# A change to a kernel

A Trainium2 kernel in raw Bass. Each change is traced through the code before it is run; then its result is given, and at the end why.

## The inputs

From the reference program:

~~~python
kernel_name = 'mk_perceiver_d4_seqx_r4_e7b688'
~~~

The reference program's inputs, by name, type and shape:

~~~text
x: float32 [32, 32, 256]
ctx_1024: float32 [32, 257, 256]
mask_BxS2_ff1: float32 [32, 257]
L0_xattn_wq: float32 [256, 256]
L0_xattn_wk: float32 [256, 256]
L0_xattn_wv: float32 [256, 256]
L0_xattn_ln_gamma: float32 [256]
L0_xattn_ln_beta: float32 [256]
L0_xattn_dense_w: float32 [256, 256]
L0_xattn_dense_b: float32 [256]
L0_attn_W_Q: float32 [256, 256]
L0_attn_W_K: float32 [256, 256]
L0_attn_W_V: float32 [256, 256]
L0_attn_W_O: float32 [256, 256]
L0_ffn_scale: float32 [256]
L0_ffn_centroids: float32 [8, 256]
L0_ffn_up_w: float32 [8, 256, 1024]
L0_ffn_down_w: float32 [8, 512, 256]
L1_xattn_ln_g: float32 [256]
L1_xattn_ln_b: float32 [256]
L1_xattn_cln_g: float32 [256]
L1_xattn_cln_b: float32 [256]
L1_xattn_Wq: float32 [256, 1024]
L1_xattn_Wkv: float32 [256, 128]
L1_xattn_Wo: float32 [1024, 256]
L1_xattn_Wff1: float32 [256, 2048]
L1_xattn_Wff2: float32 [1024, 256]
L1_attn_W_attn: float32 [1536, 256]
L1_attn_W_proj: float32 [256, 1024]
L1_ffn_gate_w: float32 [8, 256]
L1_ffn_gate_b: float32 [8]
L1_ffn_w1: float32 [8, 256, 1024]
L1_ffn_b1: float32 [8, 1024]
L1_ffn_w3: float32 [8, 256, 1024]
L1_ffn_b3: float32 [8, 1024]
L1_ffn_w2: float32 [8, 512, 256]
L1_ffn_b2: float32 [8, 256]
L1_ffn_sw1: float32 [256, 1024]
L1_ffn_sb1: float32 [1024]
L1_ffn_sw3: float32 [256, 1024]
L1_ffn_sb3: float32 [1024]
L1_ffn_sw2: float32 [512, 256]
L1_ffn_sb2: float32 [256]
L2_xattn_Wq: float32 [256, 256]
L2_xattn_bq: float32 [256]
L2_xattn_Wk: float32 [256, 256]
L2_xattn_bk: float32 [256]
L2_xattn_Wv: float32 [256, 256]
L2_xattn_bv: float32 [256]
L2_xattn_Wo: float32 [256, 256]
L2_xattn_bo: float32 [256]
L2_attn_w_q: float32 [256, 256]
L2_attn_w_k: float32 [256, 64]
L2_attn_w_v: float32 [256, 64]
L2_attn_w_o: float32 [256, 256]
L2_ffn_gate_w: float32 [8, 256]
L2_ffn_expert_w: float32 [8, 256, 256]
L3_xattn_Wq: float32 [256, 512]
L3_xattn_Wkv: float32 [256, 1024]
L3_xattn_Wout: float32 [512, 256]
L3_xattn_gm: float32 [256]
L3_xattn_bm: float32 [256]
L3_xattn_gl: float32 [256]
L3_xattn_bl: float32 [256]
L3_attn_Wq: float32 [256, 256]
L3_attn_Wk: float32 [256, 256]
L3_attn_Wv: float32 [256, 256]
L3_attn_gq: float32 [16]
L3_attn_gk: float32 [16]
L3_attn_Wo: float32 [256, 256]
L3_attn_bo: float32 [256]
L3_attn_ln_w: float32 [256]
L3_attn_ln_b: float32 [256]
L3_ffn_Wg: float32 [256, 6]
L3_ffn_bg: float32 [6]
L3_ffn_W1: float32 [6, 256, 512]
L3_ffn_b1: float32 [6, 512]
L3_ffn_W2: float32 [6, 512, 256]
L3_ffn_b2: float32 [6, 256]
~~~

## The kernel

This version passes the check below. Parts that the changes do not touch are left out, as marked.

~~~python
from contextlib import ExitStack
import concourse.bass as bass
import numpy as np
from concourse import mybir
F32 = mybir.dt.float32
ALU = mybir.AluOpType
ACT = mybir.ActivationFunctionType
AX = mybir.AxisListType
P = 128
B, S, D = 32, 32, 256
CTX = 257
NT = B * S // P
C = D // P
TB = P // S
# ... lines 15 to 24 left out
        self.X = self.sb("X", [P, NT, D])
# ... lines 26 to 31 left out
        self.before = self.consts[:, 2 * P:2 * P + NT * NT].rearrange("p (a b) -> p a b", b=NT)
# ... lines 33 to 36 left out
        self.dve_step = Steps(self, "dve_step")
# ... lines 38 to 45 left out
        self.PS = es.enter_context(nc.psum_tensor("PS", [P, 8, 512], F32))
# ... lines 47 to 53 left out
        self.norm = Norm(self)
# ... lines 55 to 78 left out
        self.mem, self.at = core.weights[layer % 2], after_slots(layer)
    def take(self, *shape):
        n = 1
        for s in shape:
            n *= s
        out = self.mem[:, self.at:self.at + n]
        self.at += n
        assert self.at <= self.mem.shape[1], self.at
        if len(shape) == 2:
            out = out.rearrange("p (a b) -> p a b", b=shape[1])
        elif len(shape) == 3:
            out = out.rearrange("p (a b c) -> p a b c", b=shape[1], c=shape[2])
        return out
def load_weights(core, sp, layer):
    w, mem = core.dram[f"pack{layer}"], core.weights[layer % 2]
    at = after_slots(layer)
# ... lines 95 to 117 left out
        self.core = core
# ... lines 119 to 165 left out
    def take(self, dve, written, tiles):
        c, nc = self.core, self.core.nc
        if written is not None:
            c.dve_step(dve, written)
        for t in tiles:
            done = nc.vector.bn_stats(c.stats[:, t, :], c.X[:, t, :])
        c.dve_step(dve, done)
        for t in tiles:
            nc.vector.bn_aggr(c.moments[:, t, :], c.stats[:, t, :])
        self.taken = True
# ... lines 176 to 196 left out
        self.core = core
# ... lines 198 to 206 left out
        for half in range(2):
# ... lines 208 to 225 left out
        for half in range(2):
# ... lines 227 to 238 left out
        for half in range(2):
# ... lines 240 to 248 left out
    def ready(self, eng, key, half=1):
# ... lines 250 to 256 left out
    def __init__(self, core, es, name, kind, scale, kv_heads=16):
        self.core, self.name, self.kind, self.scale = core, name, kind, scale
# ... lines 259 to 272 left out
        self.qk_copied, self.v_copied = sem("qk_copied"), sem("v_copied")
# ... lines 274 to 278 left out
        self.probsT_done, self.out_done, self.inverted, self.normed = sem("probsT_done"), sem("out_done"), sem("inverted"), sem("rows_normed")
        self.out_copied, self.proj_done, self.added = sem("out_copied"), sem("proj_done"), sem("added")
    def project(self, pe, xT, xT_v, wqk, wv, tiles):
        nc, PS = self.core.nc, self.core.PS
        for t in tiles:
            if t >= 2:
                pe.wait_ge(self.qk_copied, t - 1)
            for c in range(C):
                last = nc.tensor.matmul(PS[:, 4 + t % 2, 0:self.width], xT[:, c, t * P:(t + 1) * P], wqk[:, c, :], start=(c == 0), stop=(c == 1))
            last.then_inc(self.qk_done, 1)
            if t >= 2:
                pe.wait_ge(self.v_copied, t - 1)
            for c in range(C):
                last = nc.tensor.matmul(PS[:, 6 + t % 2, 0:16 * self.kv_heads], xT_v[:, c, t * P:(t + 1) * P], wv[:, c, :], start=(c == 0), stop=(c == 1))
            last.then_inc(self.v_done, 1)
    def turn_tensor(self, pe, half):
        nc, PS = self.core.nc, self.core.PS
# ... lines 296 to 313 left out
        nc, PS = self.core.nc, self.core.PS
# ... lines 315 to 322 left out
        nc, PS = self.core.nc, self.core.PS
# ... lines 324 to 328 left out
        nc, PS = self.core.nc, self.core.PS
# ... lines 330 to 350 left out
    def values(self, t):
        rows = self.V[:, t, :].rearrange("p (h d) -> p h d", d=16)
        return rows if self.kv_heads == 16 else bcast(rows, 2, 16 // self.kv_heads)
# ... lines 354 to 367 left out
    def out_bank(self, t):
        return self.core.PS[:, 4 + t % 2, 0:16 * 17].rearrange("p (n d) -> p n d", d=17)
    def attend_tensor(self, pe, wo):
        nc, PS, HT = self.core.nc, self.core.PS, self.core.HT
# ... lines 372 to 381 left out
        def weigh(t):
            pe.wait_ge(self.probsT_done, t + 1)
            pe.wait_ge(self.blocks_done, t + 1)
            if self.shared_blocks:
                pe.wait_ge(self.last_block_done, t + 1)
            if t >= 2:
                pe.wait_ge(self.normed, t - 1)
            for n in range(4):
                out = PS[:, 4 + t % 2, 0:16 * 17].rearrange("p (c b e d) -> p c b e d", c=C, b=TB, e=2)[:, n // 2, :, n % 2, :]
                for g in range(4):
                    last = nc.tensor.matmul(out[32 * g:32 * (g + 1)], self.probsT[t % 2][:, 4 * n + g, :],
                                            self.blocks[t % 3][:, 4 * n + g].rearrange("p b d -> p (b d)"), start=True, stop=True)
            last.then_inc(self.out_done, 1)
# ... lines 395 to 415 left out
        nc, PS = self.core.nc, self.core.PS
# ... lines 417 to 485 left out
        nc, PS, X = self.core.nc, self.core.PS, self.core.X
# ... lines 487 to 534 left out
class Rotation:
    def __init__(self, core, es, at, pairs, cos, sin, rows_ready):
        self.core, self.at, self.pairs, self.rows_ready = core, at, pairs, rows_ready
# ... lines 538 to 541 left out
        for k, half in enumerate(self.pairs(self.at.raw[:, t, :])):
# ... lines 543 to 555 left out
    def combine(self, dve, t):
        nc, at = self.core.nc, self.at
# ... lines 558 to 560 left out
        if at.kv_heads == 16:
            first, second = self.pairs(at.QK[:, t, :])
# ... lines 563 to 566 left out
        first, second = self.pairs(at.Q[:, t, :])
        nc.vector.tensor_tensor(first, cosines[:, 0, 0:16], sines[:, 1, 0:16], ALU.subtract)
        nc.vector.tensor_tensor(second, cosines[:, 1, 0:16], sines[:, 0, 0:16], ALU.add)
        first, second = (half.rearrange("p (k r) d -> p k r d", r=each) for half in self.pairs(at.K[:, t, :]))
# ... lines 571 to 576 left out
class Places:
    def __init__(self, core, es, name, experts, choices):
        self.core, self.E, self.K, self.T = core, experts, choices, choices * NT + experts - 1
        E, T = self.E, self.T
        sb = lambda x, shape, dt=F32: es.enter_context(core.nc.sbuf_tensor(f"{name}_{x}", shape, dt))
        self.ones = sb("ones", [P, P])
        self.tile_counts, self.before = sb("tile_counts", [P, NT, E]), sb("before", [P, NT, E])
        self.pairs = sb("pairs", [P, NT, E, NT])
        self.count, self.tiles, self.start = sb("count", [P, E]), sb("tiles", [P, E]), sb("start", [P, E])
# ... lines 586 to 589 left out
        self.counted, self.done = core.sem(f"{name}_counted"), core.sem(f"{name}_weights_placed")
# ... lines 591 to 601 left out
        nc, PS, n = self.core.nc, self.core.PS, NT * self.E
# ... lines 603 to 607 left out
        nc, PS, E = self.core.nc, self.core.PS, self.E
# ... lines 609 to 621 left out
        earlier = self.pairs[:, 1, :, 0:E]
# ... lines 623 to 652 left out
    def mark_columns(self, dve, columns):
# ... lines 654 to 661 left out
        for k in range(K):
            tiles = slice(k * NT, (k + 1) * NT)
# ... lines 664 to 669 left out
        nc, PS, N = self.core.nc, self.core.PS, self.K * NT
# ... lines 671 to 675 left out
        nc, PS, T, K = self.core.nc, self.core.PS, self.T, self.K
# ... lines 677 to 692 left out
class SortedExperts:
    def __init__(self, core, es, name, layer, kind, choices, shared=False):
        self.core, self.name, self.kind, self.layer = core, name, kind, layer
        self.E, self.K, self.S = EXPERTS[layer][0] - shared, choices, NT * shared
# ... lines 697 to 708 left out
        self.hidden, self.side = ring("hidden", [P, 4, P]), ring("side", [P, 4, P])
# ... lines 710 to 723 left out
        self.hidden_done, self.down_done, self.out_copied = sem("hidden_done"), sem("down_done"), sem("out_copied")
# ... lines 725 to 735 left out
        out, at = {}, 0
# ... lines 737 to 748 left out
    def over(self, eng, first, turn, last, steps=0):
# ... lines 750 to 767 left out
    def load(self, sp, rows, rows_done):
        S, T, places, dram = self.S, self.T, self.places, self.core.dram
        up_dram, down_dram = (dram[f"experts{self.layer}_{x}"].rearrange("e p n -> (e p) n") for x in ("up", "down"))
        for half in range(2):
            tiles = slice(4 * half, 4 * half + 4)
# ... lines 773 to 798 left out
        nc, S, T, places = self.core.nc, self.S, self.T, self.places
        at = bass.IndirectOffsetOnAxis
# ... lines 801 to 821 left out
        nc, PS, S, U = self.core.nc, self.core.PS, self.S, self.units
# ... lines 823 to 876 left out
        nc, PS = self.core.nc, self.core.PS
# ... lines 878 to 888 left out
    def scalar(self, act, between=lambda n: None):
        nc, PS, S = self.core.nc, self.core.PS, self.S
# ... lines 891 to 896 left out
        def turn(q, j, shared):
# ... lines 898 to 911 left out
            else:
                for u in range(2):
                    act.wait_ge(self.up_done, 2 * n + (u + 1))
                    at_least(act, (self.gate_done, self.hidden_done)[u], n)
                    for m in range(4):
                        nc.scalar.activation(self.side[u][:, m, :], PS[:, 2 * u, m * P:(m + 1) * P], ACT.Identity,
                                             bias=w["b1"][:, 4 * u + m:4 * u + m + 1]).then_inc(self.side_done, 1)
# ... lines 919 to 925 left out
    def vector(self, dve, between=lambda n: None, final=False):
        nc, PS, X, S, step = self.core.nc, self.core.PS, self.core.X, self.S, self.core.dve_step
# ... lines 928 to 973 left out
        for g in range(NT // 2):
            x, tiles = X[:, 2 * g:2 * g + 2, :], (2 * g, 2 * g + 1)
# ... lines 976 to 995 left out
    nc, PS, n = core.nc, core.PS, wg.shape[2]
# ... lines 997 to 1000 left out
    for half in range(2):
# ... lines 1002 to 1007 left out
def over_batches(eng, first, turn, last, enter=None, leave=None):
# ... lines 1009 to 1023 left out
        self.core = core
# ... lines 1025 to 1114 left out
def l0_cross(core, load_next):
    nc, PS, norm, dve_step, act_step = core.nc, core.PS, core.norm, core.dve_step, core.act_step
    R = 32
    PAIRS = P // R
# ... lines 1119 to 1131 left out
    with ExitStack() as es:
# ... lines 1133 to 1165 left out
        out_done, out_std = core.sem("l0x_out_done"), core.sem("l0x_out_std")
# ... lines 1167 to 1216 left out
        def _(pe):
# ... lines 1218 to 1310 left out
            def bias(bank):
                nc.tensor.matmul(PS[:, bank, :].rearrange("p (t d) -> p t d", d=D), core.ident, bcast(dense_b, 1, 2), start=True, stop=False)
            def project(pair, bank):
                for n in range(2):
                    t = 2 * pair + n
                    for c in range(C):
                        last = nc.tensor.matmul(PS[:, bank, n * D:(n + 1) * D], core.HT[:, c, t * P:(t + 1) * P], dense[:, c, :],
                                                start=False, stop=(n == 1 and c == 1))
                last.then_inc(out_done, 1)
# ... lines 1320 to 1376 left out
        def _(act):
# ... lines 1378 to 1393 left out
            def values(b):
                j = b % 2
                act.wait_ge(scale_ready, b + 1)
                if b >= 3:
                    act.wait_ge(kv_done, b - 2)
                for half in range(2):
                    last = nc.scalar.activation(vr[b % 3][:, half, :, 0:R], PS[:, 2 * j + 1, half * D:(half + 1) * D].rearrange("p (m d) -> p m d", d=R),
                                                ACT.Copy, scale=rstd[j][:, 2 * half + 1:2 * half + 2])
                last.then_inc(v_ready, 1)
# ... lines 1403 to 1484 left out
        def _(dve):
# ... lines 1486 to 1496 left out
            def keep(b):
                dve.wait_ge(kv_done, b + 1)
                A, tmp = PS[:, 4 + b % 2, 0:C * RW].rearrange("p (c r) -> p c r", c=C), kv_tmp[b % 2]
                first = nc.vector.tensor_tensor(tmp[:].rearrange("p c (m d) -> p c m d", d=R), bcast(A[:, :, 0:R], 2, PAIRS),
# ... lines 1501 to 1553 left out
            def add_out(pair, bank):
                both = slice(2 * pair, 2 * pair + 2)
                dve.wait_ge(out_std, pair + 1)
                dve_step(dve, nc.vector.reciprocal(orstd[:, both], ostd[:, both]))
                for n in range(2):
                    t = 2 * pair + n
                    last = nc.vector.scalar_tensor_tensor(core.H[:, t, :], PS[:, bank, n * D:(n + 1) * D], orstd[:, t:t + 1], gamma, ALU.mult, ALU.mult)
                dve_step(dve, last)
                return nc.vector.tensor_tensor(core.X[:, both, :], core.H[:, both, :], core.X[:, both, :], ALU.add)
# ... lines 1563 to 1621 left out
def l0_self(core, load_next):
    nc, norm, flip, dve_step = core.nc, core.norm, core.flip, core.dve_step
    w = core.arena(1)
    wqk, wv, wo = w.take(C, 2 * D), w.take(C, D), w.take(C, D)
    cos, sin, causal, side_of, batch_of = w.take(8), w.take(8), w.take(2 * S), w.take(2), w.take(TB)
    with ExitStack() as es:
        at = SelfAttention(core, es, "l0a", "softmax", 16.0 ** -0.5)
# ... lines 1629 to 1675 left out
def l0_feed_forward(core, load_next):
    nc, PS, norm, flip, dve_step = core.nc, core.PS, core.norm, core.flip, core.dve_step
    E = EXPERTS[2][0]
    w = core.arena(2)
    cent, scale, number = w.take(C, E), w.take(D), w.take(E)
    with ExitStack() as es:
# ... lines 1682 to 1716 left out
        def _(act):
# ... lines 1718 to 1722 left out
            nc.scalar.activation(size[:], size[:], ACT.Sqrt, bias=core.eps6, scale=1.0 / D).then_inc(rooted, 1)
# ... lines 1724 to 1760 left out
def l1_cross(core, load_next):
    nc, PS, norm, flip, dve_step, cn = core.nc, core.PS, core.norm, core.flip, core.dve_step, core.ctx_norm
    HB = 8
    DH = 64
    KEYS = 2 * P
    w = core.arena(3)
    wq, wkv, wo = w.take(C, HB * P), w.take(C, 2 * DH), w.take(HB, D)
    ff1, ff2 = w.take(C, 2 * HB * P), w.take(HB, D)
    ln_g, ln_b, cln_g, cln_b = w.take(C), w.take(C), w.take(C), w.take(C)
    scale = DH ** -0.5
    U = 4
    with ExitStack() as es:
# ... lines 1773 to 1775 left out
        QT = sb("QT", [P, B, HB, S])
        hidden = AT = sb("AT", [P, HB, NT * P])
# ... lines 1778 to 1789 left out
        up_done, side_done, hidden_done, ff_done, ff_added = (sem(n) for n in ("up_done", "side_done", "hidden_done", "ff_done", "ff_added"))
# ... lines 1791 to 1794 left out
        kv_done, kv_scaled, odd_in, v_done, v_copied = sem("kv_done"), sem("kv_scaled"), [sem("odd_in0"), sem("odd_in1")], sem("v_done"), sem("v_copied")
        sim_done, top_done, exps_done, total_done, probs_done = (sem(n) for n in ("sim_done", "top_done", "exps_done", "total_done", "probs_done"))
# ... lines 1797 to 1802 stand in the diff
            load_next(sp)
            for b in range(2):
# ... lines 1805 to 1833 left out
        def _(pe):
# ... lines 1835 to 1843 left out
            for n in range(2 * HB):
# ... lines 1845 to 1853 left out
            for n in range(2 * HB):
                m, half = n // 2, n % 2
                if n == 6:
                    pe.wait_ge(q_copied, 2 * HB)
# ... lines 1858 to 1868 left out
                for g in range(2):
                    for c in range(C):
                        done = nc.tensor.matmul(PS[:, 2 * (n % 2) + g, :], ff1[:, c, (g * HB + m) * P:(g * HB + m + 1) * P],
                                                core.HT[:, c, half * 512:(half + 1) * 512], start=(c == 0), stop=(c == 1))
                done.then_inc(up_done, 1)
            def keys_values(b):
                pe.wait_ge(ctxT_in[b % 2], 16 * (b // 2 + 1))
                if b:
                    pe.wait_ge(v_copied, b)
# ... lines 1878 to 1885 left out
            def sim(b):
                pe.wait_ge(kv_scaled, b + 1)
                pe.wait_ge(odd_in[b % 2], 16 * (b // 2 + 1))
                if b:
                    pe.wait_ge(exps_done, 2 * b)
                for n in range(2):
                    for par, kT in enumerate((kvT[b % 2], kT_odd[b % 2])):
                        rows = slice(DH * par, DH * (par + 1))
                        done = nc.tensor.matmul(PS[:, 2 * n + par, 0:CTX], QT[rows, b, 4 * n:4 * n + 4, :].rearrange("p h q -> p (h q)"), kT[rows, :], start=True, stop=True)
                    done.then_inc(sim_done, 1)
            def flip_probs(b):
                if b:
                    pe.wait_ge(pt_copied_act, b)
                    pe.wait_ge(pt_copied_dve, b)
                for n in range(2):
                    pe.wait_ge(probs_done, 2 * b + n + 1)
                    for half in range(2):
                        for u in (2 * n, 2 * n + 1):
                            done = nc.tensor.transpose(PS[:, 4 + half, u * P:(u + 1) * P], probs[b % 2][:, u, half * P:(half + 1) * P], core.ident[:])
                        if n:
                            done.then_inc(pt_done, 1)
            def weigh(b):
                pe.wait_ge(v_copied, b + 1)
                pe.wait_ge(pt_copied_act, b + 1)
# ... lines 1910 to 1915 stand in the diff
                            u = 2 * n + par
                            done = nc.tensor.matmul(PS[DH * par:DH * (par + 1), 7, n * P:(n + 1) * P], V[b % 3][:, half, :], probsT[b % 2][:, half, u * P:(u + 1) * P],
                                                    start=(half == 0), stop=(half == 1))
# ... lines 1919 to 1936 stand in the diff
                if b + 1 < B:
                    sim(b + 1)
# ... lines 1939 to 1954 stand in the diff
            act.wait_ge(core.weights_in[3], 16)
# ... lines 1956 to 1958 left out
            for n in range(2 * HB):
# ... lines 1960 to 1962 left out
            for n in range(2 * HB):
# ... lines 1964 to 1969 left out
            def exps(b):
                for n in range(2):
                    act.wait_ge(top_done, 2 * b + n + 1)
                    for u in (2 * n, 2 * n + 1):
                        done = nc.scalar.activation(probs[b % 2][:, u, :], PS[:, u, 0:CTX], ACT.Exp, bias=top[b % 2][:, u:u + 1], scale=-1.0,
# ... lines 1975 to 1981 left out
            def copy_out(b):
                act.wait_ge(pv_done, b + 1)
                nc.scalar.activation(AT[:, :, b * S:(b + 1) * S], PS[:, 7, 0:2 * P].rearrange("p (m q) -> p m q", m=HB), ACT.Identity, bias=V_lastT[:, b:b + 1]).then_inc(out_copied, 1)
# ... lines 1985 to 1994 left out
        def _(dve):
# ... lines 1996 to 2002 left out
            def make_hidden(n):
                m, half = n // 2, n % 2
                dve.wait_ge(side_done, n + 1)
                nc.vector.tensor_tensor(hidden[:, m, half * 512:(half + 1) * 512], PS[:, 2 * (n % 2), :], side[n % 2], ALU.mult).then_inc(hidden_done, 1)
# ... lines 2007 to 2013 left out
            def scale_keys_values(b):
                dve.wait_ge(kv_done, b + 1)
                dve.wait_ge(rstd_in[b % 2], 16 * (b // 2 + 1))
                if b >= 2:
                    dve.wait_ge(sim_done, 2 * (b - 1))
                    dve.wait_ge(odd_in[b % 2], 16 * (b // 2))
                nc.vector.tensor_tensor(kvT[b % 2][:], PS[:, 6, 0:CTX], rstd[b % 2][:], ALU.mult).then_inc(kv_scaled, 1)
            def copy_values(b):
# ... lines 2022 to 2026 left out
                nc.vector.tensor_tensor(V[b % 3][:], PS[:, 6, 0:2 * P].rearrange("p (h e) -> p h e", h=2)[:, :, DH:P], bcast(less_V[:, b, :], 1, 2), ALU.add).then_inc(v_copied, 1)
# ... lines 2028 to 2040 left out
            for n in range(4, 2 * HB):
                make_hidden(n)
                if n == 6:
# ... lines 2044 to 2060 stand in the diff
                    tops(b + 1)
                copy_probs(b)
                if b + 1 < B:
                    weights(b + 1, 0)
                if b + 3 < B:
                    scale_keys_values(b + 3)
                if b + 1 < B:
# ... lines 2068 to 2078 stand in the diff
    SETS, DH = 4, 16
    QB = SETS * C
    PAIRS = 2 * NT
    w = core.arena(4)
    wq, wk, wv, wo = w.take(C, SETS * D), w.take(C, D), w.take(C, D), w.take(SETS * C, D)
    causal, quarter_of, batch_of = w.take(4 * S), w.take(4), w.take(TB)
# ... lines 2085 to 2089 left out
    with ExitStack() as es:
# ... lines 2091 to 2095 left out
        blocks = two("blocks", [P, 16, TB, 17])
        scores, probs, probsT = (two(n, [P, 2, 16, S]) for n in ("scores", "probs", "probsT"))
        top, inverse = two("top", [P, 2, 16]), two("inverse", [P, 2, 16])
        rows, OT = two("rows", [P, 2, 16, 16]), two("OT", [P, SETS, C, P])
# ... lines 2100 to 2103 left out
        probsT_done, out_done, inverted, normed, turned = (sem(n) for n in ("probsT_done", "out_done", "inverted", "normed", "turned"))
        proj_done, added = sem("proj_done"), sem("added")
# ... lines 2106 to 2108 left out
        def kind_of(m):
            half, at = divmod(m, BLOCKS)
            return half, ("keys", at) if at < C else ("queries", at - C) if at < C + QB else ("values", 4 * half + 2 * (at - C - QB))
# ... lines 2112 to 2125 left out
        def _(pe):
# ... lines 2127 to 2135 left out
            def project(m):
                half, (what, at) = kind_of(m)
                if m >= BLOCKS:
                    copied(m - 1)
                elif m >= 4:
                    copied(m - 4)
                bank = PS[:, bank_of(m), :]
                if what == "values":
                    for t in (at, at + 1):
                        for c in range(C):
                            done = nc.tensor.matmul(bank[:, (t % 2) * D:(t % 2 + 1) * D], core.HT[:, c, t * P:(t + 1) * P], wv[:, c, :],
                                                    start=(c == 0), stop=(c == 1))
                else:
                    weight = wk if what == "keys" else wq
                    for c in range(C):
                        done = nc.tensor.matmul(bank, weight[:, c, at * P:(at + 1) * P], core.HT[:, c, half * 512:(half + 1) * 512], start=(c == 0), stop=(c == 1))
                done.then_inc(block_done, 1)
            def compare(n):
# ... lines 2154 to 2162 left out
                for i in range(2):
                    for c in range(C):
                        for r in range(2):
                            at = slice(64 * r, 64 * (r + 1))
                            for b in range(TB):
                                done = nc.tensor.matmul(PS[b * S:(b + 1) * S, 2 * (n % 2) + r, i * D + c * P:i * D + (c + 1) * P],
                                                        QT[at, C * (2 * (n % 2) + i) + c, t * P + b * S:t * P + (b + 1) * S],
                                                        K4[at, c, TB * t + b].rearrange("p j k -> p (j k)"), start=True, stop=True)
                done.then_inc(scores_done, 1)
            def weigh(n):
                t = n // 2
                pe.wait_ge(probsT_done, n + 1)
                pe.wait_ge(values_spread, t + 1)
                if n:
                    pe.wait_ge(normed, n)
                else:
                    copied(BLOCKS - 1)
                for i in range(2):
                    for m in range(4):
                        out = PS[:, 4 + i, 0:16 * 17].rearrange("p (c b e d) -> p c b e d", c=C, b=TB, e=2)[:, m // 2, :, m % 2, :]
                        for g in range(4):
                            done = nc.tensor.matmul(out[32 * g:32 * (g + 1)], probsT[n % 2][:, i, 4 * m + g, :],
                                                    blocks[t % 2][:, 4 * m + g].rearrange("p b d -> p (b d)"), start=True, stop=True)
                done.then_inc(out_done, 1)
            def combine(n):
# ... lines 2188 to 2196 left out
                if n % 2:
                    done.then_inc(proj_done, 1)
# ... lines 2199 to 2228 left out
        def _(act):
# ... lines 2230 to 2235 left out
            def spread_values(t):
# ... lines 2237 to 2239 left out
                if t >= 2:
                    act.wait_ge(out_done, 2 * (t - 1))
# ... lines 2242 to 2260 left out
        def _(dve):
# ... lines 2262 to 2281 left out
            def invert(n):
                dve.wait_ge(out_done, n + 1)
# ... lines 2284 to 2289 left out
            def turn_probs(n):
                dve.wait_ge(exps_done, n + 1)
                if n >= 2:
                    dve.wait_ge(out_done, n - 1)
                nc.vector.transpose(probsT[n % 2][:].rearrange("p i h k -> p (i h k)"), probs[n % 2][:].rearrange("p i h k -> p (i h k)")).then_inc(probsT_done, 1)
            def turn_rows(n):
                dve.wait_ge(normed, n + 1)
                if n >= 4 and n % 2 == 0:
                    dve.wait_ge(proj_done, n // 2 - 1)
                nc.vector.transpose(OT[n // 2 % 2][:, 2 * (n % 2):2 * (n % 2) + 2].rearrange("p i c q -> p (i c q)"),
                                    rows[n % 2][:].rearrange("p i h d -> p (i h d)")).then_inc(turned, 1)
            def add(t):
                dve.wait_ge(proj_done, t + 1)
# ... lines 2303 to 2322 left out
def l1_feed_forward(core, load_next):
    nc, PS, norm, flip, dve_step = core.nc, core.PS, core.norm, core.flip, core.dve_step
    E = EXPERTS[5][0] - 1
    w = core.arena(5)
    wg, bg, number = w.take(C, E), w.take(E), w.take(E)
    with ExitStack() as es:
# ... lines 2329 to 2331 left out
        first, second, chosen = sb("first", [P, NT, E]), sb("second", [P, NT, E]), sb("chosen", [P, NT, E])
# ... lines 2333 to 2383 left out
        def _(dve):
# ... lines 2385 to 2401 left out
            nc.vector.tensor_tensor(chosen[:], first[:], second[:], ALU.add).then_inc(chosen_done, 1)
# ... lines 2403 to 2418 left out
def l2_cross(core, load_next):
    nc, PS, norm, flip, dve_step = core.nc, core.PS, core.norm, core.flip, core.dve_step
    w = core.arena(6)
    wq, wk, wv, wo = w.take(C, D), w.take(C, D), w.take(C, D), w.take(C, D)
# ... lines 2423 to 2427 left out
    R = 32
    with ExitStack() as es:
# ... lines 2430 to 2432 left out
        queries, AT = sb("queries", [P, B, C, 2, S]), sb("AT", [P, C, NT * P])
# ... lines 2434 to 2443 left out
        k_done, v_done, k_copied, v_copied = (sem(n) for n in ("k_done", "v_done", "k_copied", "v_copied"))
# ... lines 2445 to 2449 left out
        pv_done, first_half_done, at_done, out_done = (sem(n) for n in ("pv_done", "first_half_done", "at_done", "out_done"))
# ... lines 2451 to 2478 left out
        def _(pe):
# ... lines 2480 to 2510 left out
            def sim(b):
                pe.wait_ge(k_copied, 2 * b + 2)
                if b:
                    pe.wait_ge(exps_done, 2 * b)
                for r in range(U):
                    for c in range(C):
                        rows = slice(R * r, R * (r + 1))
                        last = nc.tensor.matmul(PS[64 * c:64 * (c + 1), r, 0:CTX], queries[rows, b, c, :, :].rearrange("p h q -> p (h q)"),
                                                kT[b % 2][rows, c, :], start=True, stop=True)
                    if r % 2:
                        last.then_inc(sim_done, 1)
            def flip_probs(b):
                pe.wait_ge(probs_done, 2 * b + 2)
                for half in range(2):
                    if half and b + 1 < B:
                        pe.wait_ge(v_copied, b + 2)
                    for u in range(U):
                        last = nc.tensor.transpose(PS[:, 4 + half, u * P:(u + 1) * P], probs[b % 2][:, u, half * P:(half + 1) * P], core.ident[:])
                    last.then_inc(pt_done, 1)
            def weigh(b):
                pe.wait_ge(pt_copied_act, b + 1)
                pe.wait_ge(pt_copied_dve, b + 1)
                if b:
                    pe.wait_ge(at_done, b)
                for c in range(C):
                    for half in range(2):
                        for r in range(U):
                            last = nc.tensor.matmul(PS[R * r:R * (r + 1), 7, c * 64:(c + 1) * 64], V[b % 3][:, half, c * P + R * r:c * P + R * (r + 1)],
                                                    probsT[b % 2][:, half, r, c * 64:(c + 1) * 64], start=(half == 0), stop=(half == 1))
                last.then_inc(pv_done, 1)
# ... lines 2541 to 2558 left out
            for t in range(NT):
# ... lines 2560 to 2562 left out
                if t % 2:
                    done.then_inc(out_done, 1)
            core.keep_busy(0, 4)
        @block.scalar
        def _(act):
# ... lines 2568 to 2573 left out
            for half in range(2):
                act.wait_ge(q_done, half + 1)
                for h in range(2):
                    nc.scalar.activation(queries[:, half * (B // 2):(half + 1) * (B // 2), 0, h, :], PS[:, half, :].rearrange("p (b q) -> p b q", q=S),
                                         ACT.Identity, bias=q_bias[:, 0, h:h + 1], scale=q_scale[:, h:h + 1]).then_inc(q_copied_act, 1)
            def copy_keys(b):
                for n, o in enumerate((1, 0)):
                    act.wait_ge(k_done, 2 * b + n + 1)
                    nc.scalar.activation(kT[b % 2][:, o, :], PS[:, 4 + 2 * o, 0:CTX], ACT.Identity, bias=bk[:, o:o + 1]).then_inc(k_copied, 1)
# ... lines 2583 to 2606 left out
        def _(dve):
# ... lines 2608 to 2619 left out
            def copy_values(b):
# ... lines 2621 to 2625 left out
                nc.vector.tensor_tensor(V[b % 3][:], PS[:, 5, :].rearrange("p (k d) -> p k d", k=2), bcast(V_last[:, b, :], 1, 2), ALU.subtract).then_inc(v_copied, 1)
# ... lines 2627 to 2665 left out
            for n in range(NT // 2):
                x = core.X[:, 2 * n:2 * n + 2, :]
                dve_step(dve, nc.vector.tensor_tensor(x, x, bcast(bo, 1, 2), ALU.add))
                dve.wait_ge(out_done, n + 1)
                written = nc.vector.tensor_tensor(x, PS[:, 4 + n, :].rearrange("p (t d) -> p t d", t=2), x, ALU.add)
                norm.take(dve, written, (2 * n, 2 * n + 1))
def l2_self(core, load_next):
    nc, norm, flip, dve_step = core.nc, core.norm, core.flip, core.dve_step
    w = core.arena(7)
    KV_HEADS = 4
    HEADS = 16 + KV_HEADS
    wqk, wv, wo = w.take(C, HEADS * 16), w.take(C, KV_HEADS * 16), w.take(C, D)
# ... lines 2678 to 2680 left out
        at = SelfAttention(core, es, "l2a", "capped", cap, KV_HEADS)
        at.tanh_scale = 16.0 ** -0.5 / cap
# ... lines 2683 to 2739 left out
def l2_feed_forward(core, load_next):
    nc, PS, norm, flip, dve_step = core.nc, core.PS, core.norm, core.flip, core.dve_step
    E = 8
# ... lines 2743 to 2816 left out
def l3_cross(core, load_next):
    nc, PS, norm, flip, cn = core.nc, core.PS, core.norm, core.flip, core.ctx_norm
    HEADS, DH = 8, 64
    M = HEADS // 2
# ... lines 2821 to 2823 left out
    wq, wkT, wv, wout = w.take(C, M * P), w.take(M, D), w.take(C, M * P), w.take(M, D)
    gm, bm, gl, bl = w.take(C), w.take(C), w.take(C), w.take(C)
    gm_row, bm_row, gl_row, bl_row = w.take(D), w.take(D), w.take(D), w.take(D)
    scale = DH ** 0.5
    with ExitStack() as es:
# ... lines 2829 to 2831 left out
        QT = OT = sb("QT", [P, M, NT * P])
        QW = sb("QW", [P, C, B, HEADS, S])
        hat, tokens = ([QT[:, j, at:at + 2 * D].rearrange("p (h d) -> p h d", h=2) for j in range(2)] for at in (0, 2 * D))
        rest, last_rows, v_bias = sb("rest", [P, B, P]), cn.last, sb("v_bias", [P, M])
# ... lines 2836 to 2848 left out
        sim_done, top_done, exps_done, total_done, probs_done = (sem(n) for n in ("sim_done", "top_done", "exps_done", "total_done", "probs_done"))
        pt_done, pt_copied, rest_copied = sem("pt_done"), sem("pt_copied"), sem("rest_copied")
        pv_done, px_copied, out_done, out_act, out_dve, proj_done = (sem(n) for n in ("pv_done", "px_copied", "out_done", "out_act", "out_dve", "proj_done"))
        last_stored, last_dram = sem("last_stored"), nc.dram_tensor("last_dram", (B, D), F32).ap()
        block = es.enter_context(nc.Block())
        @block.sync
        def _(sp):
            def load_natural(b):
                sp.dma_start(ctx[b % 2][:], core.dram["ctx"][b, 0:2 * P, :].rearrange("(h p) d -> p h d", p=P)).then_inc(ctx_in[b % 2], 16)
            def load_transposed(b):
# ... lines 2859 to 2871 left out
            for f in range(TB):
                for c in range(C):
                    sp.dma_start(rest[DH * c + 1:DH * c + REST, :, :].rearrange("q (t f) d -> q f t d", f=TB)[:, f], core.H[f * S:(f + 1) * S, :, c * P:(c + 1) * P]).then_inc(rest_in, 16)
# ... lines 2875 to 2880 left out
        def _(pe):
# ... lines 2882 to 2884 left out
            for m in range(M):
# ... lines 2886 to 2891 left out
            for n in range(2 * M):
# ... lines 2893 to 2899 left out
            def sim(b):
                pe.wait_ge(keys_done, b + 1)
                pe.wait_ge(latents_placed, b + 1)
                if b >= 2:
                    pe.wait_ge(exps_done, b - 1)
                for u in range(2):
                    for c in range(C):
                        done = nc.tensor.matmul(PS[:, 2 * (b % 2) + u, 0:KEYS], QW[:, c, b, 4 * u:4 * u + 4, :].rearrange("p h q -> p (h q)"), keysT[b % 2][:, c, :],
                                                start=(c == 0), stop=(c == 1))
                done.then_inc(sim_done, 1)
            def flip_probs(b):
                pe.wait_ge(probs_done, 2 * b + 2)
                for half in range(2):
                    for u in range(2):
                        done = nc.tensor.transpose(PS[:, 4, half * 2 * P + u * P:half * 2 * P + (u + 1) * P], probs[b % 2][:, u, half * P:(half + 1) * P], core.ident[:])
                done.then_inc(pt_done, 1)
                for u in range(2):
                    done = nc.tensor.transpose(PS[:, 5, u * P:(u + 1) * P], probs[b % 2][:, u, 2 * P:3 * P], core.ident[:])
                done.then_inc(pt_done, 1)
            def weigh(b):
                pe.wait_ge(pt_copied, b + 1)
                pe.wait_ge(tokens_done, b + 1)
                pe.wait_ge(rest_copied, b + 1)
                if b == 0:
                    pe.wait_ge(rest_in, 16 * 10)
                else:
                    pe.wait_ge(px_copied, b)
                for c in range(C):
                    for half in range(2):
                        nc.tensor.matmul(PS[:, 6 + c, 0:2 * P], tokens[b % 2][:, half, c * P:(c + 1) * P], probsT[b % 2][:, half, :], start=(half == 0), stop=False)
                for c in range(C):
                    half = slice(DH * c, DH * (c + 1))
                    done = nc.tensor.matmul(PS[:, 6 + c, 0:2 * P], rest[half, b, :], probsT_rest[b % 2][half, :], start=False, stop=True)
                done.then_inc(pv_done, 1)
            pe.wait_ge(q_copied, 2 * M)
# ... lines 2935 to 2943 left out
            pe.wait_ge(qw_act, HEADS * C)
# ... lines 2945 to 2974 stand in the diff
            act.wait_ge(core.weights_in[9], 16)
            norm.scalar_twice(act)
            norm.scalar_rows(act, core.X, core.H, normed_done)
            act.wait_ge(v_bias_done, 1)
            nc.scalar.copy(v_bias[:], PS[:, 7, 0:M]).then_inc(v_bias_copied, 1)
            flip.scalar(act, core.HT, gl, bl)
            for n in range(2 * M):
                act.wait_ge(q_done, n + 1)
                nc.scalar.copy(QT[:, n // 2, (n % 2) * 512:(n % 2 + 1) * 512], PS[:, 4 + n % 4, :]).then_inc(q_copied, 1)
            def normalise(b):
# ... lines 2985 to 2987 left out
                for h in range(2):
                    done = nc.scalar.activation(hat[b % 2][:, h, :], ctx[b % 2][:, h, :], ACT.Identity, bias=cn.shift[:, b, h:h + 1], scale=cn.rstd[:, b, h:h + 1])
                done.then_inc(hat_done, 1)
            def exps(b):
# ... lines 2992 to 2994 left out
                for u in range(2):
                    done = nc.scalar.activation(probs[b % 2][:, u, 0:KEYS], PS[:, 2 * (b % 2) + u, 0:KEYS], ACT.Exp, bias=top[b % 2][:, u:u + 1], scale=scale,
# ... lines 2997 to 3008 left out
            def copy_px(b):
                act.wait_ge(pv_done, b + 1)
                nc.scalar.copy(QW[:, :, b, :, :].rearrange("p c h q -> p c (h q)"), PS[:, 6:8, 0:2 * P]).then_inc(px_copied, 1)
# ... lines 3012 to 3020 left out
            for b in range(B):
                copy_probs(b)
                copy_rest(b)
                if b + 2 < B:
# ... lines 3025 to 3033 stand in the diff
            dve.wait_ge(core.x_in, 16)
# ... lines 3035 to 3071 left out
            for b in range(B - 2):
                tops(b + 2)
                if b + 3 < B:
                    shift_keys(b + 3)
                reciprocals(b + 2)
# ... lines 3077 to 3090 stand in the diff
            pool.wait_ge(core.weights_in[9], 16)
            nc.gpsimd.tensor_tensor(last_rows[:], cn.last[:], gm_row[0:B, :], ALU.mult).then_inc(last_done, 1)
# ... lines 3093 to 3099 left out
            pool.wait_ge(q_done, 2 * M)
# ... lines 3101 to 3132 left out
def l3_self(core, load_next):
    nc, norm, flip, dve_step = core.nc, core.norm, core.flip, core.dve_step
    w = core.arena(10)
    wqk, wv, wo = w.take(C, 2 * D), w.take(C, D), w.take(C, D)
    gate = w.take(2, 16)
    bo, ln_w, ln_b, side_of, batch_of = w.take(D), w.take(C), w.take(C), w.take(2), w.take(TB)
    sharp, threshold = 15.0, 0.29514
    with ExitStack() as es:
        at = SelfAttention(core, es, "l3a", "resonance", sharp)
        shift = core.sb("l3a_shift", [P, 1], es)
        at.resonance_bias = shift[:]
# ... lines 3144 to 3157 left out
        def _(pe):
# ... lines 3159 to 3165 left out
            at.attend_tensor(pe, wo)
# ... lines 3167 to 3193 left out
        def _(dve):
# ... lines 3195 to 3201 left out
            for t in range(NT + 2):
# ... lines 3203 to 3211 left out
                if t >= 2:
# ... lines 3213 to 3216 left out
                    dve.wait_ge(at.v_copied, u + 1)
                    nc.vector.tensor_tensor(at.values(u), at.values(u), bcast(gates[:, u, 16:32], 2, 16), ALU.mult).then_inc(gated, 1)
# ... lines 3219 to 3223 left out
def l3_feed_forward(core, load_next):
    nc, PS, norm, flip, dve_step = core.nc, core.PS, core.norm, core.flip, core.dve_step
    E = EXPERTS[11][0]
    w = core.arena(11)
    wg, bg, number = w.take(C, E), w.take(E), w.take(E)
    with ExitStack() as es:
# ... lines 3230 to 3232 left out
        first, second, chosen = sb("first", [P, NT, E]), sb("second", [P, NT, E]), sb("chosen", [P, NT, E])
# ... lines 3234 to 3277 left out
        def _(dve):
# ... lines 3279 to 3289 left out
            nc.vector.tensor_tensor(chosen[:], first[:], second[:], ALU.add).then_inc(chosen_done, 1)
# ... lines 3291 to 3301 left out
def begin(core):
    nc = core.nc
    with nc.Block(no_gpsimd_drain=True) as block:
        @block.sync
        def _(sp):
            for first, last, done in zip(FIRST_PARTS, FIRST_PARTS[1:], (core.weights_in[0], core.vectors_in)):
                sp.dma_start(core.weights[0][:, first:last], core.dram["pack0"][:, first:last]).then_inc(done, 16)
# ... lines 3309 to 3315 left out
        core = Core(nc, es, dram)
# ... lines 3317 to 3424 left out
~~~

## The check

Each version is built for the chip and then run in the instruction-level simulator with its race detector on. The run must end, and the outputs must be finite and agree with the reference within bounds. A version can fail by a data race, a semaphore race, a deadlock, NaN or inf, wrong values, a read of memory that it has not written, or a refusal by the build. The simulator fills memory that was never written with NaN and refuses most reads of bytes that still belong to an earlier tile.

## Change 1, to the kernel above

~~~diff
--- before.py
+++ after.py
@@ -1797,6 +1797,10 @@
         pt_done, pt_copied_act, pt_copied_dve = (sem(n) for n in ("pt_done", "pt_copied_act", "pt_copied_dve"))
         pv_done, out_copied, out_done = sem("pv_done"), sem("out_copied"), sem("out_done")
         block = es.enter_context(nc.Block())
+        def ff_bank(t):
+            return t % 3 if t < NT - 1 else 7
+        def out_bank(t):
+            return (6, 5, 4, 1)[t // 2]
         @block.sync
         def _(sp):
             cn.load(sp, slots)
@@ -1910,6 +1914,8 @@
                 pe.wait_ge(pt_copied_dve, b + 1)
                 if b:
                     pe.wait_ge(out_copied, b)
+                else:
+                    pe.wait_ge(ff_added, NT)
                 for n in range(2):
                     for half in range(2):
                         for par in range(2):
@@ -1919,18 +1925,27 @@
                 done.then_inc(pv_done, 1)
             pe.wait_ge(hidden_done, 2 * HB)
             pe.wait_ge(less_v_done, 1)
-            for t in range(NT):
+            def feed_forward(t):
+                for m in range(HB):
+                    done = nc.tensor.matmul(PS[:, ff_bank(t), 0:D], hidden[:, m, t * P:(t + 1) * P], ff2[:, m, :], start=(m == 0), stop=(m == HB - 1))
+                done.then_inc(ff_done, 1)
+            def project(t):
+                pe.wait_ge(out_copied, TB * t + TB)
+                for m in range(HB):
+                    done = nc.tensor.matmul(PS[:, out_bank(t), (t % 2) * D:(t % 2 + 1) * D], AT[:, m, t * P:(t + 1) * P],
+                                            wo[:, m, :], start=(m == 0), stop=(m == HB - 1))
+                done.then_inc(out_done, 1)
+            for t in range(NT - 1):
                 if t >= 3:
                     pe.wait_ge(ff_added, t - 2)
-                for m in range(HB):
-                    done = nc.tensor.matmul(PS[:, t % 3, 0:D], hidden[:, m, t * P:(t + 1) * P], ff2[:, m, :], start=(m == 0), stop=(m == HB - 1))
-                done.then_inc(ff_done, 1)
+                feed_forward(t)
                 if t in (0, 4):
                     keys_values(t // 4)
                 elif t in (2, 6):
                     flip_values(t // 4)
-            pe.wait_ge(ff_added, NT)
+            pe.wait_ge(ff_added, NT - 1)
             sim(0)
+            feed_forward(NT - 1)
             keys_values(2)
             flip_values(2)
             for b in range(B):
@@ -1939,16 +1954,16 @@
                 flip_probs(b)
                 if b + 3 < B:
                     keys_values(b + 3)
+                if b == B - 2:
+                    pe.wait_ge(v_copied, B)
+                    project(0)
+                elif b == B - 1:
+                    project(1)
                 weigh(b)
                 if b + 3 < B:
                     flip_values(b + 3)
-            pe.wait_ge(out_copied, B)
-            for t in range(NT):
-                for m in range(HB):
-                    done = nc.tensor.matmul(PS[:, 4 + t // 2, (t % 2) * D:(t % 2 + 1) * D], AT[:, m, t * P:(t + 1) * P],
-                                            wo[:, m, :], start=(m == 0), stop=(m == HB - 1))
-                if t % 2:
-                    done.then_inc(out_done, 1)
+            for t in range(2, NT):
+                project(t)
             core.keep_busy(0, 4)
         @block.scalar
         def _(act):
@@ -2044,17 +2059,27 @@
                     dve.wait_ge(last_v_done, 1)
                     nc.vector.tensor_copy(V_lastT[:], PS[:, 6, 0:B]).then_inc(last_v_copied, 1)
                     nc.vector.tensor_copy(less_V_rows[:], PS[0:B, 6, DH:P]).then_inc(less_v_done, 1)
-            for t in range(NT):
+            def add_feed_forward(t):
                 dve.wait_ge(ff_done, t + 1)
-                nc.vector.tensor_tensor(core.X[:, t, :], PS[:, t % 3, 0:D], core.X[:, t, :], ALU.add).then_inc(ff_added, 1)
+                nc.vector.tensor_tensor(core.X[:, t, :], PS[:, ff_bank(t), 0:D], core.X[:, t, :], ALU.add).then_inc(ff_added, 1)
+            def add_out(tiles):
+                first, n = tiles[0], len(tiles)
+                dve.wait_ge(out_done, tiles[-1] + 1)
+                x = core.X[:, first:first + n, :]
+                at = (first % 2) * D
+                written = nc.vector.tensor_tensor(x, PS[:, out_bank(first), at:at + n * D].rearrange("p (t d) -> p t d", t=n), x, ALU.add)
+                norm.take(dve, written, tiles)
+            for t in range(NT - 1):
+                add_feed_forward(t)
                 if t in (1, 5):
                     scale_keys_values(t // 4)
-                elif t in (3, 7):
+                elif t in (3, 6):
                     copy_values(t // 4)
             tops(0)
-            scale_keys_values(2)
             for n in range(2):
                 weights(0, n)
+            add_feed_forward(NT - 1)
+            scale_keys_values(2)
             copy_values(2)
             for b in range(B):
                 if b + 1 < B:
@@ -2068,11 +2093,8 @@
                     weights(b + 1, 1)
                 if b + 3 < B:
                     copy_values(b + 3)
-            for n in range(NT // 2):
-                dve.wait_ge(out_done, n + 1)
-                x = core.X[:, 2 * n:2 * n + 2, :]
-                written = nc.vector.tensor_tensor(x, PS[:, 4 + n, :].rearrange("p (t d) -> p t d", t=2), x, ALU.add)
-                norm.take(dve, written, (2 * n, 2 * n + 1))
+            for tiles in ((0, 1), (2, 3), (4, 5), (6,), (7,)):
+                add_out(tiles)
         cn.loads = B // cn.SLOTS
 def l1_self(core, load_next):
     nc, PS, norm, flip = core.nc, core.PS, core.norm, core.flip
@@ -2945,30 +2967,33 @@
             pe.wait_ge(qw_dve, HEADS * C)
             sim(0)
             sim(1)
-            for b in range(B):
-                flip_probs(b)
-                if b + 2 < B:
-                    sim(b + 2)
-                weigh(b)
-            pe.wait_ge(px_copied, B)
-            for n in range(2 * M):
-                m, half = n // 2, n % 2
+            def values(n):
+                half, m = divmod(n, M)
+                pe.wait_ge(px_copied, (half + 1) * (B // 2))
                 if n >= 2:
-                    pe.wait_ge((out_act, out_dve)[n % 2], n // 2)
+                    pe.wait_ge(*((out_act, n - 1) if n - 2 < M else (out_dve, n - 1 - M)))
                 for par in range(2):
                     for c in range(C):
                         at = (2 * m + par) * DH
                         done = nc.tensor.matmul(PS[DH * par:DH * (par + 1), n % 2, :], wv[:, c, at:at + DH], QW[:, c, half * (B // 2):(half + 1) * (B // 2), 2 * m + par, :],
                                                 start=(c == 0), stop=(c == 1))
                 done.then_inc(out_done, 1)
-            pe.wait_ge(out_act, M)
-            pe.wait_ge(out_dve, M)
+            for b in range(B):
+                flip_probs(b)
+                if b + 2 < B:
+                    sim(b + 2)
+                if b == B - 1:
+                    values(0)
+                weigh(b)
+            for n in range(1, 2 * M):
+                values(n)
             for t in range(NT):
+                if t % 4 == 0:
+                    pe.wait_ge((out_act, out_dve)[t // 4], M)
                 for m in range(M):
                     done = nc.tensor.matmul(PS[:, 4 + t // 2, (t % 2) * D:(t % 2 + 1) * D], OT[:, m, t * P:(t + 1) * P], wout[:, m, :],
                                             start=(m == 0), stop=(m == M - 1))
-                if t % 2:
-                    done.then_inc(proj_done, 1)
+                done.then_inc(proj_done, 1)
             core.keep_busy(0, 4)
         @block.scalar
         def _(act):
@@ -3025,9 +3050,9 @@
                     normalise(b + 2)
                     exps(b + 2)
                 copy_px(b)
-            for n in range(0, 2 * M, 2):
-                act.wait_ge(out_done, n + 1)
-                nc.scalar.activation(OT[:, n // 2, 0:512], PS[:, 0, :], ACT.Identity, bias=v_bias[:, n // 2:n // 2 + 1]).then_inc(out_act, 1)
+            for m in range(M):
+                act.wait_ge(out_done, m + 1)
+                nc.scalar.activation(OT[:, m, 0:512], PS[:, m % 2, :], ACT.Identity, bias=v_bias[:, m:m + 1]).then_inc(out_act, 1)
             norm.load_table(act)
         @block.vector
         def _(dve):
@@ -3077,14 +3102,16 @@
                 if b + 4 < B:
                     scale_keys(b + 4)
             dve.wait_ge(v_bias_copied, 1)
-            for n in range(1, 2 * M, 2):
-                dve.wait_ge(out_done, n + 1)
-                nc.vector.tensor_scalar(OT[:, n // 2, 512:1024], PS[:, 1, :], v_bias[:, n // 2:n // 2 + 1], None, ALU.add).then_inc(out_dve, 1)
-            for n in range(NT // 2):
-                dve.wait_ge(proj_done, n + 1)
-                x = core.X[:, 2 * n:2 * n + 2, :]
-                written = nc.vector.tensor_tensor(x, PS[:, 4 + n, :].rearrange("p (t d) -> p t d", t=2), x, ALU.add)
-                norm.take(dve, written, (2 * n, 2 * n + 1))
+            for m in range(M):
+                dve.wait_ge(out_done, M + m + 1)
+                nc.vector.tensor_scalar(OT[:, m, 512:1024], PS[:, m % 2, :], v_bias[:, m:m + 1], None, ALU.add).then_inc(out_dve, 1)
+            for tiles in ((0, 1), (2, 3), (4, 5), (6,), (7,)):
+                first, n = tiles[0], len(tiles)
+                dve.wait_ge(proj_done, tiles[-1] + 1)
+                x = core.X[:, first:first + n, :]
+                at = (first % 2) * D
+                written = nc.vector.tensor_tensor(x, PS[:, 4 + first // 2, at:at + n * D].rearrange("p (t d) -> p t d", t=n), x, ALU.add)
+                norm.take(dve, written, tiles)
         @block.gpsimd
         def _(pool):
             nc.gpsimd.memset(rest[:], 0.0).then_inc(zeros_set, 1)
~~~

### Trace

1. Hunks in order.
- l1_cross setup: `ff_bank(t)` gives banks 0, 1, 2 cyclically, and 7 for t = 7. `out_bank(t)` gives 6, 5, 4, 1 per pair of tiles.
- PE `weigh(0)`: new wait `ff_added >= NT`.
- PE feed-forward: tile 7 moves behind `sim(0)`. `project(t)` waits for `out_copied` and increments `out_done` per tile.
- PE batch loop: `project(0)` at b = 30, `project(1)` at b = 31, tiles 2 to 7 after the loop.
- DVE: `add_feed_forward(7)` and `scale_keys_values(2)` move behind `weights(0, n)`; `copy_values(1)` comes at t = 6.
- DVE tail: `add_out` over (0,1), (2,3), (4,5), (6,), (7,).
- l3_cross PE: `values(n)` is ordered by half, with `values(0)` before `weigh(31)`; `proj_done` counts per tile.
- l3_cross ACT and DVE: ACT takes the first halves, DVE the second, through banks `m % 2`; the DVE tail has the same five groups.

2. Can the new feed-forward order deadlock? PE runs ff(0), keys(0), ff(1), ff(2), flip_values(0), ff(3) after `ff_added` 1, then ff(4) after 2. `keys_values(1)` needs `v_copied` 1, which DVE produces after add 3; that add needs only `ff_done` 4. `flip_values(1)` follows ff(6), and DVE scales batch 1 after add 5. DVE then adds tile 6 and copies values 1, making `v_copied` 2. PE passes `ff_added` 7, issues `sim(0)`, ff(7), then `keys_values(2)`, which needs `v_copied` 2. All counts are available. DVE does tops(0), weights(0) and add 7, then scales batch 2, whose `sim_done >= 2` is already met by `sim(0)`. No cycle shows in the printed lines.

3. Does `sim(0)` overwrite unread feed-forward sums? It writes banks 0 to 3. Tiles 0 to 6 lie in banks 0 to 2, and `pe.wait_ge(ff_added, NT - 1)` means all seven were read. Tile 7 is in bank 7. The next printed writer of that bank is `weigh(0)`, which now waits for `ff_added` 8. Closed.

4. `hidden = AT`: can `copy_out` destroy activations that ff(7) still needs? ff(7) reads columns 896 to 1023. The first AT write waits for `pv_done` 1, signalled by `weigh(0)` after `ff_added` 8. Every feed-forward matmul has completed by then. Closed by the new wait.

5. Are the early projections reading finished AT? `project(0)` waits for `out_copied` 4, covering batches 0 to 3, columns 0 to 127. `project(1)` waits for 8, `project(7)` for 32. At b = 30 PE has issued `weigh(29)`, so waiting for 4 or 8 cannot block. Later `copy_out` calls write other columns.

6. Are their banks free? Bank 6 last holds the values of batch 31; `pe.wait_ge(v_copied, B)` closes that read, and DVE reaches copy 31 in its b = 28 trip. Banks 5 and 4 last hold flip_probs(31); `weigh(31)` waits for both `pt_copied` counts at 32 before `project(2)`. Bank 1 last holds `sim(31)`; flip_probs(31) waits for `probs_done` 64, so its scores have become probabilities. `project(1)` starts a new group in bank 6 with start=True: this clears bits, not data, and the tile 0 group is already closed, so its sum stays.

7. `core.keep_busy(0, 4)` follows the projections, and bank 1 now holds output. Its body is left out. Whether it touches only bank 0 cannot be read here, so no finding rests on it.

8. DVE tail of l1_cross. For pairs, `out_done >= 2, 4, 6` comes after the last matmul of the bank, as each pair owns one bank. For (6,), DVE waits `dve.wait_ge(out_done, 7)` and reads `PS[:, out_bank(first), at:at + n * D]`: bank 1, columns 0 to 255, all partitions. What is PE doing then? `project(6)` incremented to 7, and `project(7)` follows at once after `out_copied` 32. It writes bank 1, columns 256 to 511, all partitions. No wait in `project(7)` names a DVE read of tile 6, and the DVE wait for 7 does not cover `project(7)`. Nothing orders the two.

9. Is it harmless because columns differ? The Trainium skill's PSUM page says no: a TensorE write and a VectorE read in one bank and quadrant at once are a `PSUM_COLLISION`, even at disjoint columns, and it asks for guarding by bank and quadrant. The bytes are disjoint, so only a bank-level check sees this.

10. Could timing separate them? DVE may still be busy with (4,5), but if it has drained, it wakes exactly as `project(7)` begins its eight matmuls. No edge keeps them apart. The old code signalled `if t % 2: done.then_inc(out_done, 1)`, that is, only once a bank was complete; this guard is gone.

11. l3_cross `values`. n = 0: bank 0, px 16; `sim(30)`, its previous writer, is consumed, since flip_probs(31) waited for `probs_done` 64. n = 2 waits `out_act` 1, n = 5 waits `out_act` 4, n = 6 waits `out_dve` 1, n = 7 waits `out_dve` 2. ACT m reads bank m % 2 after `out_done` m + 1; DVE after 5 + m. Banks and counts agree with n % 2.

12. OT aliases QT, and hat and tokens lie in QT[:, 0:2]. Could ACT overwrite them early, now that `out_done` 1 precedes `weigh(31)`? ACT reaches its OT loop after `copy_px(31)`, hence after `pv_done` 32, and `weigh(31)` had waited for the tokens. DVE writes the token half after `out_done` 5, and n = 4 needs `px_copied` 32. Closed.

13. l3 projection: t = 0 waits `out_act` 4, and tiles 0 to 3 read columns 0 to 511; t = 4 waits `out_dve` 4. Correct halves. Banks 6 and 7 are free through `px_copied` 32. The tail repeats step 8: after `proj_done` 7, DVE reads bank 7 columns 0 to 255 while the t = 7 matmuls write columns 256 to 511, with no wait between.

14. Shapes: (7,) gives `at = 256`, n = 1 and a [P, 1, 256] operand; `norm.take` loops over the tuple. DVE has one PSUM input. Legal.

15. Weighing: aliases, counts and values hold up in the printed lines. The one fault is the bank shared by tiles 6 and 7, met first in l1_cross bank 1 and again in l3_cross bank 7. It is unordered in the code; the remaining doubt is whether the detector judges by bank or by byte. The forecast is a PSUM bank conflict reported as a data race.

Verdict before the run: it fails with a data race (chance of passing: 42 in 100).

### Result

The version failed with a data race.

~~~text
PsumBankConflict: PSUM bank conflict (core 0): DVE READ(PS) and the earlier PE WRITE(PS) both use PSUM bank 1, partitions 0-31, and nothing orders them: the earlier instruction is PE instruction #3135 and engine DVE is only synchronized with PE instructions through #3127.
Prior Instruction I-7080 :  PE Matmult out=[dt.float32@PS_set+768:[[4096, 128], [1, 256]]] in=[dt.float32@weights1_set+4096:[[10640, 128], [1, 256]], dt.float32@l1x_AT_set+8064:[[8192, 128], [1, 128]]] start_tensor_calc=False stop_tensor_calc=True tile_size=(128, 128) tile_position=(0, 0)  update:S[l1x_out_done]++1
Current Instruction I-8397 : DVE TensorTensor wait:S[l1x_out_done]>=7 out=[dt.float32@X_set+1536:[[2048, 128], [1, 256]]] in=[dt.float32@PS_set+512:[[4096, 128], [1, 256]], dt.float32@X_set+1536:[[2048, 128], [1, 256]]] op=AluOpType.add  update:S[dve_step]++1
~~~

## Trying a fix

Step 8 found it: I-8397 waits for `l1x_out_done` 7 and is covered through PE #3127, while `project(7)`, #3135, writes PS+768, also bank 1. Step 13 gives the same slip in `l3_cross`. Tile 7 needs its own bank in both, which keeps the split adds.

~~~diff
--- before.py
+++ after.py
@@ -1801,5 +1801,5 @@
             return t % 3 if t < NT - 1 else 7
         def out_bank(t):
-            return (6, 5, 4, 1)[t // 2]
+            return (6, 5, 4, 1)[t // 2] if t < NT - 1 else 7
         @block.sync
         def _(sp):
@@ -2873,4 +2873,6 @@
         pv_done, px_copied, out_done, out_act, out_dve, proj_done = (sem(n) for n in ("pv_done", "px_copied", "out_done", "out_act", "out_dve", "proj_done"))
         last_stored, last_dram = sem("last_stored"), nc.dram_tensor("last_dram", (B, D), F32).ap()
+        def out_bank(t):
+            return 4 + t // 2 if t < NT - 1 else 3
         block = es.enter_context(nc.Block())
         @block.sync
@@ -2992,5 +2994,5 @@
                     pe.wait_ge((out_act, out_dve)[t // 4], M)
                 for m in range(M):
-                    done = nc.tensor.matmul(PS[:, 4 + t // 2, (t % 2) * D:(t % 2 + 1) * D], OT[:, m, t * P:(t + 1) * P], wout[:, m, :],
+                    done = nc.tensor.matmul(PS[:, out_bank(t), (t % 2) * D:(t % 2 + 1) * D], OT[:, m, t * P:(t + 1) * P], wout[:, m, :],
                                             start=(m == 0), stop=(m == M - 1))
                 done.then_inc(proj_done, 1)
@@ -3111,5 +3113,5 @@
                 x = core.X[:, first:first + n, :]
                 at = (first % 2) * D
-                written = nc.vector.tensor_tensor(x, PS[:, 4 + first // 2, at:at + n * D].rearrange("p (t d) -> p t d", t=n), x, ALU.add)
+                written = nc.vector.tensor_tensor(x, PS[:, out_bank(first), at:at + n * D].rearrange("p (t d) -> p t d", t=n), x, ALU.add)
                 norm.take(dve, written, tiles)
         @block.gpsimd
~~~

In `l1_cross`, tile 7 takes bank 7, which `out_copied` 32 frees before `project(7)`. In `l3_cross` it takes bank 3, whose `sim(31)` scores were consumed before `probs_done` 64. Both ends use one `out_bank`, and counts stay. The remaining risk is the left-out `keep_busy(0, 4)`: if it touches bank 1 or 3, another conflict follows. It likely stays in bank 0. `l3_cross` may also hide a fault that the first run never reached. Passing is more likely. Chance of passing: 82 in 100.

The patched version passed the check.

The pass bears out the bank sharing named for `l1_cross`; the patched version was not run on a chip. The patch cures it: tiles 6 and 7 have separate banks, with no added wait and nothing of the change given up. No run tested the `l3_cross` move alone: the printed lines call for it as they do in `l1_cross`, but its share in the pass is not shown. That `core.keep_busy(0, 4)` stays in bank 0 was a guess at left-out lines.

## Why change 1 failed

The rule that decides the case is order by bank and quadrant, not by bytes; it comes from the PSUM page of the Trainium skill, and the message applies it. Before the change the pair was protected because the count rose only after both tiles of a bank, and one instruction read them together.

A run on a chip would go wrong when the two overlap: the skill gives status 1004 and mostly wrong data for a colliding reader.

The trace in hindsight. The forecast was right. Step 8 decided it; steps 9 and 10 supplied the bank rule and the lost `if t % 2` guard. Step 15's doubt whether the detector judges by bank or by byte is settled: by bank. Step 13's second fault, in l3_cross, was not shown by the failing run, which stopped at the first; the patched version lacks it, with tile 7 in bank 3. Step 7 drew no finding from the left-out body of `core.keep_busy(0, 4)`; the patched version keeps that call with l1_cross output in bank 1 and l3_cross output in bank 3, and passed.

To carry over. When a change splits a per-bank completion signal into per-tile signals, check whether the next tile's matmuls may still write, in the same quadrants, the bank that the reader now opens early, even at other columns, with nothing to order the two.
